# A change to a kernel

A Trainium2 kernel in Tile. Each change is traced through the code before it is run; then its result is given, and at the end why.

## The inputs

From the reference program:

~~~python
kernel_name = 'mk_xattn_seq_d1_seqx_r4_28c815'
~~~

The reference program's inputs, by name, type and shape:

~~~text
x: float32 [128, 128, 256]
ctx_1024: float32 [128, 128, 256]
L0_xattn_Wq: float32 [256, 256]
L0_xattn_bq: float32 [256]
L0_xattn_Wk: float32 [256, 256]
L0_xattn_bk: float32 [256]
L0_xattn_Wv: float32 [256, 256]
L0_xattn_bv: float32 [256]
L0_xattn_Wo: float32 [256, 256]
L0_xattn_bo: float32 [256]
L0_xattn_ln1_g: float32 [256]
L0_xattn_ln1_b: float32 [256]
L0_xattn_W1: float32 [256, 1024]
L0_xattn_b1: float32 [1024]
L0_xattn_W2: float32 [1024, 256]
L0_xattn_b2: float32 [256]
L0_xattn_ln2_g: float32 [256]
L0_xattn_ln2_b: float32 [256]
~~~

## The kernel

This version passes the check below. Parts that the changes do not touch are left out, as marked.

~~~python
from contextlib import ExitStack
import concourse.bass as bass
import concourse.tile as tile
from concourse import mybir
from concourse.masks import make_identity
from concourse._compat import with_exitstack
F32 = mybir.dt.float32
AF = mybir.ActivationFunctionType
ALU = mybir.AluOpType
AX = mybir.AxisListType
P = 128
NEG_INF = -1e30
LN_EPS = 1e-5
@with_exitstack
def tile_cross_attention_block(
    ctx: ExitStack,
    tc: tile.TileContext,
    x: bass.AP,
    c: bass.AP,
    Wq: bass.AP,
    Wk: bass.AP,
    Wv: bass.AP,
# ... lines 23 to 36 left out
):
    nc = tc.nc
    B, S, D = x.shape
    assert S == P
    DFF = W1.shape[1]
    H = 16
    DK = D // H
    KC = D // P
    FC = DFF // P
    TP = 2 * P
    NS = P // 32
    HH = H // 2
    NP = B // 2
    HP = P // 2
    QSCALE = 1.0 / DK ** 0.5
    ET = mybir.EngineType
# ... lines 53 to 55 left out
    const = ctx.enter_context(tc.tile_pool(name="const", bufs=1))
    loads = ctx.enter_context(tc.tile_pool(name="loads", bufs=3))
    proj = ctx.enter_context(tc.tile_pool(name="proj", bufs=2))
    soft = ctx.enter_context(tc.tile_pool(name="soft", bufs=1))
    ffn = ctx.enter_context(tc.tile_pool(name="ffn", bufs=2))
    small = ctx.enter_context(tc.tile_pool(name="small", bufs=2))
    dram = ctx.enter_context(
        tc.tile_pool(name="dram", bufs=2, space=bass.MemoryType.DRAM)
    )
    psum = ctx.enter_context(tc.tile_pool(name="psum", bufs=1, space=bass.MemoryType.PSUM))
    states = {}
    blocks_of, tokens_of = {}, {}
    def load(ps, both="xc"):
        n = len(ps)
        for which in both:
            src = x if which == "x" else c
            t = loads.tile(
                [P, KC, n * 2 * NS, 32], F32, tag=f"{which}b{n}", name=f"{which}b_{ps[0]}",
# ... lines 74 to 82 left out
    def load_tokens(g, us=slice(0, 4)):
        if g not in tokens_of:
            tokens_of[g] = loads.tile([P, 4, D], F32, tag="x", name=f"x_{g}", bufs=2)
        nc.sync.dma_start(
            tokens_of[g][:, us], x[4 * g + us.start : 4 * g + us.stop].rearrange("b p d -> p b d")
        )
    def weight(w, name):
        n = w.shape[0] // P
        t = const.tile([P, n, w.shape[1]], F32, tag=name, name=name)
        nc.sync.dma_start(t, w.rearrange("(k p) n -> p k n", p=P))
        return t
    def column(v, name):
        t = const.tile([P, v.shape[1]], F32, tag=name, name=name)
        nc.scalar.dma_start(t, v)
        return t
    def chunks(v, name):
        t = const.tile([P, KC], F32, tag=name, name=name)
        nc.scalar.dma_start(t, v.rearrange("o (k p) -> p (o k)", p=P))
        return t
    def row(v, name):
        t = const.tile([P, v.shape[1]], F32, tag=name, name=name)
        nc.sync.dma_start(t, v.to_broadcast([P, v.shape[1]]))
        return t
# ... lines 106 to 108 left out
    c_first = loads.tile([P, 4, D], F32, tag="cb2", name="c_first", bufs=2)
# ... lines 110 to 115 left out
    power = const.tile([P, 2, 1], F32, tag="power", name="power")
    nc.gpsimd.memset(power, -0.5)
    ident = const.tile([P, P], F32, tag="ident", name="ident")
    make_identity(nc, ident)
    table = const.tile([P, 2, 1], F32, tag="table", name="table")
# ... lines 121 to 137 left out
    be1b_r = const.tile([P, D], F32, tag="be1b_r", name="be1b_r")
    neg = const.tile([P, 2, HP], F32, tag="neg", name="neg")
# ... lines 140 to 145 left out
    one = const.tile([1, P], F32, tag="one", name="one")
    nc.gpsimd.memset(one, 1.0)
    half4 = const.tile([P, 2, NS], F32, tag="half4", name="half4")
    half = const.tile([P, 2], F32, tag="half", name="half")
# ... lines 150 to 161 left out
    for i in range(2):
        vz = const.tile([P, 2, HH, 4, DK], F32, tag=f"vz{i}", name=f"vz{i}")
        nc.gpsimd.memset(vz, 0.0)
        vzs.append(vz)
        vd = const.tile([P, 2, HH, 2, DK], F32, tag=f"vd{i}", name=f"vd{i}")
        nc.gpsimd.memset(vd, 0.0)
        vds.append(vd)
    cxT = const.tile([P, KC, 2, P], F32, tag="cxT", name="cxT")
    nc.gpsimd.memset(cxT, 0.0)
    bov_r = const.tile([P, D], F32, tag="bov_r", name="bov_r")
    turns = [0]
    def at_bank(i, name):
        return psum.tile([P, 512], F32, tag=f"b{i}", name=name)
    def empty(n):
        for _ in range(n):
            nc.tensor.nop(hint="pad", nofuse=True)
    def bank(name):
        turns[0] += 1
        return at_bank(4 + turns[0] % 4, name)
    def transposed(src, name):
        pt = bank(name)
        for k in range(KC):
            for s in range(2):
                at = (2 * k + s) * P
                nc.tensor.transpose(
                    pt[:, at : at + P], src[:, s, k * P : (k + 1) * P], ident
                )
        return pt
    def across(dst, src, name, queue):
        n = src.shape[2]
        mid = dram.tile([NS, NS, 32, n], F32, tag=name[: name.index("_")], name=name)
        for i in range(NS):
            queue.dma_start(
                mid[i].rearrange("j b n -> b j n"), src[32 * i : 32 * i + 32]
            )
        queue.dma_start(dst, mid.rearrange("i j b n -> (j b) i n"))
    def tokens(p, which):
        st = states.setdefault(p, {})
        st[which + "T"] = proj.tile([P, KC, TP], F32, tag=which + "T", name=f"{which}T_{p}")
        nc.vector.transpose(
            st[which + "T"], blocks_of.pop((which, p)).rearrange("p k u f -> p k (u f)")
        )
    def add_bo(p):
        st = states[p]
        st["xb"] = proj.tile([P, 2, D], F32, tag="xb", name=f"xb_{p}")
        nc.gpsimd.tensor_tensor(
            st["xb"], tokens_of[p // 2][:, p % 2 * 2 : p % 2 * 2 + 2], bov_r[:, None, :].to_broadcast([P, 2, D]), ALU.add
        )
    def project(w, src, ps):
        for m in range(KC):
            for k in range(KC):
                nc.tensor.matmul(
                    ps[:, m * TP : (m + 1) * TP], w[:, k, m * P : (m + 1) * P], src[:, k, :],
                    start=(k == 0), stop=(k == KC - 1),
                )
        return ps
    def queries(p):
        st = states[p]
        st["qT"] = proj.tile([P, KC, TP], F32, tag="qT", name=f"qT_{p}")
        pq = project(wq, st["xT"], at_bank(4, f"pq_{p}") if p > 3 else bank(f"pq_{p}"))
        for m in range(KC):
            nc.scalar.activation(
                st["qT"][:, m, :], pq[:, m * TP : (m + 1) * TP], AF.Identity,
                bias=bqs_c[:, m : m + 1], scale=QSCALE,
            )
    def keys(p):
        project_keys(p)
        copy_keys(p)
    def project_keys(p):
        st = states[p]
        st["kT"] = proj.tile([P, KC, 2, TP], F32, tag="kT", name=f"kT_{p}")
        st["pk"] = project(wk, st["cT"], at_bank(0, f"pk_{p}") if p > 3 else bank(f"pk_{p}"))
    def copy_keys(p):
        st = states[p]
        pk = st.pop("pk")
        for m in range(KC):
            for e in range(2):
                nc.scalar.activation(
                    st["kT"][:, m, e, :], pk[:, m * TP : (m + 1) * TP], AF.Identity,
                    bias=bkh[:, m, e : e + 1], scale=half[:, e : e + 1],
                )
    def values(p):
        st = states[p]
        pv = st["pv"] = at_bank(4 if p == NP - 1 else 1, f"pv_{p}") if p > 3 else bank(f"pv_{p}")
        for s in range(2):
            for k in range(KC):
                nc.tensor.matmul(
                    pv[:, s * D : (s + 1) * D], st["cT"][:, k, s * P : (s + 1) * P], wv[:, k, :],
                    start=(k == 0), stop=(k == KC - 1),
                )
    def values_out(p):
        spread_values(p)
        stack_values(p)
    def spread_values(p):
        st = states[p]
        pv = st["pv"]
        st["vz"], st["vd"] = vzs[p % 2], vds[p % 2]
        for s in range(2):
            nc.scalar.copy(
                st["vz"][:, s, :, 0:4:3, :],
                pv[:, s * D : (s + 1) * D].rearrange("p (r e d) -> p r e d", e=2, d=DK),
            )
    def stack_values(p):
        st = states[p]
        pv = st.pop("pv")
        for e in range(2):
            nc.scalar.copy(
                st["vd"][e * HP : (e + 1) * HP, :, :, e, :].rearrange("p s r d -> p (s r) d"),
                pv[:HP].rearrange("p (u e d) -> p u e d", e=2, d=DK)[:, :, e, :],
            )
    def wide(name):
        return soft.tile([P, NS * (H + HH) * 32], F32, tag="wide", name=name, bufs=4)
    def room(p, hi):
        st = states[p]
        if "sm" not in st:
            st["sm"] = wide(f"sm_{p}")
        at = H * P if not hi else 0
        n = P if hi else HP
        st["sm", hi] = st["sm"][:, at : at + H * n].rearrange("p (h j) -> p h j", j=n)
        st["nmx", hi] = small.tile([P, H], F32, tag=f"nmx{hi}", name=f"nmx{hi}_{p}")
    def scores(p, hi):
        st = states[p]
        n = P if hi else HP
        sps = [at_bank(r, f"pss{hi}_{p}_{r}") for r in range(NS)]
        for m in range(KC):
            for s in range(2):
                first = s * P
                for r in range(NS):
                    strip = slice(32 * r, 32 * r + 32)
                    nc.tensor.matmul(
# ... lines 292 to 295 left out
                        st["kT"][strip, m, :, first : first + n],
                        start=True, stop=True,
                    )
        st["sps", hi] = sps
        room(p, hi)
    def scores_both(p):
        st = states[p]
        for hi in range(2):
            st["sps", hi] = [
                at_bank(r if hi else (6, 7, 4, 5)[r], f"pss{hi}_{p}_{r}") for r in range(NS)
            ]
            room(p, hi)
        one, two = (0, 1), (2, 3)
        for strips, hi, m in (
            (two, 0, 0), (one, 1, 0), (two, 0, 1), (one, 1, 1),
            (two, 1, 0), (two, 1, 1), (one, 0, 0), (one, 0, 1),
        ):
            n = P if hi else HP
            for s in range(2):
                for r in strips:
                    strip, first = slice(32 * r, 32 * r + 32), s * P
                    nc.tensor.matmul(
                        st["sps", hi][r][
                            s * HP : (s + 1) * HP, m * 2 * n : (m + 1) * 2 * n
                        ].rearrange("p (e j) -> p e j", e=2),
                        st["qT"][strip, m, first + hi * HP : first + hi * HP + HP],
                        st["kT"][strip, m, :, first : first + n],
                        start=True, stop=True,
                    )
    def mask(p, hi, rs):
        st = states[p]
        n = P if hi else HP
        no = neg.rearrange("p u j -> p (u j)") if hi else neg[:, 1, :]
        for r in rs:
            nc.vector.tensor_tensor(
                st["sm", hi][:, 4 * r : 4 * r + 4, :],
                st["sps", hi][r][:, : 4 * n].rearrange("p (n j) -> p n j", j=n),
                no[:, None, :].to_broadcast([P, 4, n]),
                ALU.add,
            )
    def maximum(p, hi, part):
        st = states[p]
        n = P if hi else HP
        sm, nmx = st["sm", hi], st["nmx", hi]
        nc.vector.tensor_reduce(nmx[:, part], sm[:, part, :], AX.X, ALU.max, negate=True)
        nc.gpsimd.tensor_tensor(
            sm[:, part, :], sm[:, part, :],
            nmx[:, part, None].to_broadcast([P, part.stop - part.start, n]), ALU.add,
        )
    def exponential(p, hi, part):
        sm = states[p]["sm", hi]
        nc.scalar.activation(sm[:, part, :], sm[:, part, :], AF.Exp)
    ALL, ONE, TWO = slice(0, H), slice(0, HH), slice(HH, H)
    def sums(p, hi, part):
        st = states[p]
        sm = st["sm", hi]
        n = sm.shape[2]
        rs = small.tile([P, H], F32, tag=f"rs{hi}", name=f"rs{hi}_{p}_{part.start}")
        if ("su", hi) in st:
            su, rs = st["su", hi][:, part], rs[:, part]
        else:
            su = small.tile([P, H], F32, tag=f"su{hi}", name=f"su{hi}_{p}_{part.start}")
            su, rs = su[:, part], rs[:, part]
            nc.vector.tensor_reduce(su, sm[:, part, :], AX.X, ALU.add)
        nc.vector.reciprocal(rs, su)
        nc.gpsimd.tensor_tensor(
            sm[:, part, :], sm[:, part, :],
            rs[:, :, None].to_broadcast([P, part.stop - part.start, n]), ALU.mult,
        )
    def turn(p, hi, t):
        st = states[p]
        if "tb" not in st:
            st["tb"] = wide(f"tb_{p}").rearrange("p (j n) -> p j n", j=NS)
        at = (t if hi else 2) * 256
        nc.vector.transpose(
            st["tb"][:, :, at : at + 256].rearrange("p j (n a) -> p n j a", a=32),
            st["sm", hi].rearrange("p h j -> p (h j)")[:, t * 1024 : (t + 1) * 1024].rearrange(
                "p (n j a) -> p n j a", j=NS, a=32
            ),
        )
    def bring(p, queue, which):
        st = states[p]
        if "pT" not in st:
            pT = st["pT whole"] = wide(f"pT_{p}").rearrange("p (i n) -> p i n", i=NS)
            st["pT"] = pT.rearrange("p i (n a) -> p i n a", a=32)
        for u in which:
            i, j = u // NS, u % NS
            queue.dma_start(
                st["pT whole"][32 * j : 32 * j + 32, i, :], st["tb"][32 * i : 32 * i + 32, j, :]
            )
    def turn_on_pe(p, hi, ts):
        st = states[p]
        sm = st["sm", hi].rearrange("p h j -> p (h j)")
        if "pT" not in st:
            pT = wide(f"pT_{p}").rearrange("p (i n) -> p i n", i=NS)
            st["pT"] = pT.rearrange("p i (n a) -> p i n a", a=32)
        for t in ts:
            pt = bank(f"ptp{hi}_{p}_{t}")
            for i in range(4):
                at = (4 * t + i) * P
                nc.tensor.transpose(pt[:, i * P : (i + 1) * P], sm[:, at : at + P], ident)
            n = 4 * t if hi else H + 4 * t
            nc.scalar.copy(
                st["pT"][:, :, n : n + 4, :].rearrange("p i n a -> p n i a"),
                pt.rearrange("p (n i a) -> p n i a", i=NS, a=32),
            )
    def weigh(p):
        st = states[p]
        pT = st.pop("pT")
        pc = at_bank(7, f"pc_{p}") if p > 1 else bank(f"pc_{p}")
        for m in range(KC):
            for s in range(2):
                at = (m * 2 + s) * P
                for j in range(NS):
                    nc.tensor.matmul(
                        pc[32 * j : 32 * j + 32, at : at + HP],
                        st["vd"][:, s, 4 * m + j].rearrange("p e d -> p (e d)"),
                        pT[:, 2 * s : 2 * s + 2, H + 2 * j + m, :],
                        start=True, stop=True,
                    )
            for s in range(2):
                at = (m * 2 + s) * P
                for e in range(2):
                    for j in range(NS):
                        nc.tensor.matmul(
                            pc[32 * j : 32 * j + 32, at + HP : at + P],
                            st["vz"][:, s, 4 * m + j, 2 * e : 2 * e + 2, :].rearrange(
                                "p e d -> p (e d)"
                            ),
                            pT[:, 2 * s : 2 * s + 2, 4 * j + 2 * m + e, :],
                            start=(e == 0), stop=(e == 1),
                        )
        st["pc"] = pc
    def context(p):
        pc = states[p].pop("pc").rearrange("p (u i) -> p u i", i=P)
        nc.scalar.copy(cxT.rearrange("p m s i -> p (m s) i")[:, :, 1:], pc[:, :, 1:])
    def attention_out(p):
        st = states[p]
        po = st["po"] = at_bank(5, f"po_{p}") if p > 1 else bank(f"po_{p}")
        for s in range(2):
            for k in range(KC):
                nc.tensor.matmul(
                    po[:, s * D : (s + 1) * D], cxT[:, k, s, :], wo[:, k, :],
                    start=(k == 0), stop=(k == KC - 1),
                )
    def stats(p, t, i):
        st = states[p]
        mv = st["mv", i] = small.tile([P, 2, 2], F32, tag=f"mv{i}", name=f"mv{i}_{p}")
        for s in range(2):
            bs = small.tile([P, 6], F32, tag="bs", name=f"bs{i}_{p}_{s}", bufs=4)
            nc.vector.bn_stats(bs, t[:, s])
            nc.vector.bn_aggr(mv[:, s], bs)
    def deviation(p, i):
        st = states[p]
        ve = small.tile([P, 2, 1], F32, tag=f"ve{i}", name=f"ve{i}_{p}")
        sd = st["sd", i] = small.tile([P, 2, 1], F32, tag=f"sd{i}", name=f"sd{i}_{p}")
        nc.gpsimd.tensor_scalar(ve, st["mv", i][:, :, 1:2], LN_EPS, None, ALU.add)
        nc.gpsimd.tensor_tensor(sd, ve, power, ALU.pow)
    def attention_sum(p):
        st = states[p]
        t1 = st["t1"] = ffn.tile([P, 2, D], F32, tag="t1", name=f"t1_{p}")
        nc.vector.tensor_tensor(
            t1, st.pop("po").rearrange("p (s d) -> p s d", s=2), st.pop("xb"), ALU.add
        )
    def attention_stats(p):
        stats(p, states[p]["t1"], 1)
        deviation(p, 1)
    def norm1(p):
        st = states[p]
        x1 = st["x1"] = ffn.tile([P, 2, D], F32, tag="x1", name=f"x1_{p}")
        t1, mv, sd = st.pop("t1"), st.pop(("mv", 1)), st.pop(("sd", 1))
        for s in range(2):
            if p != 1:
                nc.scalar.activation(
                    x1[:, s], t1[:, s], AF.Identity, bias=st["nb", 1][:, s], scale=sd[:, s]
                )
                continue
            nc.vector.tensor_scalar(
                x1[:, s], t1[:, s], mv[:, s, 0:1], sd[:, s], ALU.subtract, ALU.mult
            )
    def residual1(p, engine=nc.gpsimd):
        st = states[p]
        x1b = st["x1b"] = ffn.tile([P, 2, D], F32, tag="x1b", name=f"x1b_{p}", bufs=3)
        engine.tensor_tensor(
            x1b, st["x1"], g1_r[:, None, :].to_broadcast([P, 2, D]), ALU.mult
        )
        engine.tensor_tensor(
            x1b, x1b, be1b_r[:, None, :].to_broadcast([P, 2, D]), ALU.add
        )
    def shift(p, i):
        st = states[p]
        nb = st["nb", i] = small.tile([P, 2, 1], F32, tag=f"nb{i}", name=f"nb{i}_{p}")
        for s in range(2):
            nc.gpsimd.tensor_scalar(
                nb[:, s], st["mv", i][:, s, 0:1], st["sd", i][:, s], -1.0, ALU.mult, ALU.mult
            )
    def scale_and_shift(p):
        st = states[p]
        deviation(p, 2)
        shift(p, 2)
    def norm2(p):
        st = states[p]
        t2, sd, nb = st["t2"], st["sd", 2], st["nb", 2]
        for s in range(2):
            nc.scalar.activation(
                t2[:, s], t2[:, s], AF.Identity, bias=nb[:, s], scale=sd[:, s]
            )
    def finish(p):
        t2 = states[p]["t2"]
        nc.gpsimd.tensor_tensor(t2, t2, g2_r[:, None, :].to_broadcast([P, 2, D]), ALU.mult)
        nc.gpsimd.tensor_tensor(t2, t2, be2_r[:, None, :].to_broadcast([P, 2, D]), ALU.add)
    def norm_alone(t2, mean, sd):
        nc.vector.scalar_tensor_tensor(t2, t2, mean, g2_r, ALU.subtract, ALU.mult)
        nc.vector.scalar_tensor_tensor(t2, t2, sd, be2_r, ALU.mult, ALU.add)
    def store(p):
        nc.sync.dma_start(
            out[2 * p : 2 * p + 2].rearrange("b p d -> p b d"), states.pop(p)["t2"]
        )
    b1e_c = const.tile([P, FC], F32, tag="b1e_c", name="b1e_c")
    b1s = const.tile([P, DFF // NS], F32, tag="b1s", name="b1s")
    def fold_norm1():
        ps = bank("ps_b1")
        n = DFF // NS
        for k in range(KC):
            for j in range(NS):
                nc.tensor.matmul(
                    ps[32 * j : 32 * j + 1, :n].rearrange("o (p u) -> o p u", p=P),
                    be1_c[:, k : k + 1],
                    w1[:, k, j * n : (j + 1) * n].rearrange("d (u p) -> d p u", p=P),
                    start=(k == 0), stop=(k == KC - 1),
                )
        for j in range(NS):
            at = slice(32 * j, 32 * j + 1)
            nc.scalar.copy(b1s[at], ps[at, :n])
    def add_b1():
        for j in range(NS):
            nc.sync.dma_start(
                b1e_c[:, 2 * j : 2 * j + 2],
                b1s[32 * j : 32 * j + 1].rearrange("o (p u) -> o p u", p=P),
            )
    def scale_w1():
        for k in range(KC):
            nc.scalar.activation(
                w1[:, k, :], w1[:, k, :], AF.Identity, bias=0.0, scale=g1_c[:, k : k + 1]
            )
    def fold_values():
        ps = bank("ps_bv")
        for k in range(KC):
            nc.tensor.matmul(
                ps[:, :D], bvw[:, k, :], wo[:, k, :], start=(k == 0), stop=False
            )
        nc.tensor.matmul(ps[:, :D], one, bo_r[0:1], start=False, stop=True)
        return ps
    def add_values(ps):
        nc.scalar.copy(bov_r, ps[:, :D])
    def turn_x1(p, queue=nc.sync):
        st = states[p]
        tb = ffn.tile([P, NS, 4 * 32], F32, tag="tbx", name=f"tbx_{p}")
        nc.vector.transpose(
            tb.rearrange("p j (u a) -> p u j a", a=32),
            st["x1"].rearrange("p s (k j a) -> p (s k) j a", k=KC, a=32),
        )
        x1T = ffn.tile([P, NS, 4 * 32], F32, tag="x1T", name=f"x1T_{p}")
        across(x1T, tb, f"x1t_{p}", queue)
        st["x1T"] = x1T.rearrange("p i (s k a) -> p s i k a", s=2, k=KC)
    def turn_x1_on_pe(p):
        st = states[p]
        x1T = ffn.tile([P, NS, 4 * 32], F32, tag="x1T", name=f"x1T_{p}")
# ... lines 564 to 567 left out
        for k in range(KC):
            if p == 0:
# ... lines 570 to 572 left out
                )
            else:
                nc.scalar.copy(st["x1T"][:, :, :, k, :], pt[:, k])
    def hidden(p, fs, between=None, banks=(2, 3, 4, 0)):
        st = states[p]
        if fs[0] == 0:
            st["hT"] = ffn.tile([P, FC, TP], F32, tag="hT", name=f"hT_{p}", bufs=1)
        for f in fs[::2]:
            if p == 0:
                ph = bank(f"ph_{p}_{f}")
            else:
                ph = at_bank(banks[f // 2], f"ph_{p}_{f}")
            for i in range(2):
                for k in range(KC):
                    nc.tensor.matmul(
                        ph[:, i * TP : (i + 1) * TP].rearrange("p (s i a) -> p s i a", s=2, a=32),
                        w1[:, k, (f + i) * P : (f + i + 1) * P], st["x1T"][:, :, :, k, :],
                        start=(k == 0), stop=(k == KC - 1),
                    )
                    if p == 1:
                        empty(3 if f else 2)
            for i in range(2):
                nc.scalar.activation(
                    st["hT"][:, f + i, :], ph[:, i * TP : (i + 1) * TP], AF.Relu,
                    bias=(b1e_c if p else b1_c)[:, f + i : f + i + 1], scale=1.0,
                )
            if between:
                between(f)
    def second(p, s, fs=range(FC), pad=0):
        st = states[p]
        if s == 0 and fs[0] == 0:
            st["py"] = at_bank(6, f"py_{p}")
        for f in fs:
            nc.tensor.matmul(
                st["py"][:, s * D : (s + 1) * D], st["hT"][:, f, s * P : (s + 1) * P],
                w2[:, f, :], start=(f == 0), stop=(f == FC - 1),
            )
            for _ in range(pad):
                nc.tensor.nop(hint="pad", nofuse=True)
    def second_sum(p):
        st = states[p]
        t2 = st["t2"] = ffn.tile([P, 2, D], F32, tag="t2", name=f"t2_{p}")
        nc.vector.tensor_tensor(
            t2, st.pop("py").rearrange("p (s d) -> p s d", s=2), st.pop("x1b"), ALU.add
        )
    def mask_high(p, rs):
        st = states[p]
        for r in rs:
            ps = st["sps", 1][r].rearrange("p (n j) -> p n j", j=P)
            nc.vector.tensor_tensor(
                ps[:, :, HP:], ps[:, :, HP:], neg[:, 1, None, :].to_broadcast([P, 4, HP]), ALU.add
            )
        for r in rs:
            nc.vector.tensor_reduce(
                st["nmx", 1][:, 4 * r : 4 * r + 4],
                st["sps", 1][r].rearrange("p (n j) -> p n j", j=P), AX.X, ALU.max, negate=True,
            )
    def low_maximum(p):
        st = states[p]
        nc.vector.tensor_reduce(st["nmx", 0], st["sm", 0], AX.X, ALU.max, negate=True)
    def exponential_by_head(p, hi, heads, summed=False):
        st = states[p]
        if summed and ("su", hi) not in st:
            st["su", hi] = small.tile([P, H], F32, tag=f"sa{hi}", name=f"sa{hi}_{p}")
        sm, nmx = st["sm", hi], st["nmx", hi]
        for h in heads:
            src = st["sps", 1][h // 4][:, h % 4 * P : h % 4 * P + P] if hi else sm[:, h, :]
            nc.scalar.activation(sm[:, h, :], src, AF.Exp, bias=nmx[:, h : h + 1], scale=1.0, **(
                {"accum_out": st["su", hi][:, h : h + 1]} if summed else {}
            ))
    wt = const.tile([P, 4, FC // 2, P], F32, tag="wt", name="wt")
    def combine_w2():
        w = w2.rearrange("p (k e) (h d) -> p e h k d", e=2, h=2)
        nc.gpsimd.tensor_tensor(wt[:, 0], w[:, 0, 1], w[:, 0, 0], ALU.subtract)
        nc.gpsimd.tensor_tensor(wt[:, 1], w[:, 1, 1], wt[:, 0], ALU.subtract)
        nc.gpsimd.tensor_tensor(wt[:, 2], w[:, 1, 1], w[:, 0, 1], ALU.subtract)
        nc.gpsimd.tensor_tensor(wt[:, 3], w[:, 1, 0], wt[:, 1], ALU.subtract)
    def combine_hidden(p, engines):
        st = states[p]
        h = st["hT"].rearrange("p (k e) (s t) -> p e s k t", e=2, s=2)
        hs = st["hS"] = ffn.tile([P, 4, FC // 2, P], F32, tag="hS", name=f"hS_{p}", bufs=1)
        one, two = engines
        one.tensor_tensor(hs[:, 0], h[:, 0, 1], h[:, 1, 1], ALU.add)
        two.tensor_tensor(hs[:, 2], h[:, 0, 0], h[:, 0, 1], ALU.subtract)
        one.tensor_tensor(hs[:, 1], hs[:, 0], h[:, 0, 0], ALU.subtract)
        two.tensor_tensor(hs[:, 3], h[:, 1, 0], hs[:, 1], ALU.subtract)
    def second_by_seven(p):
        st = states[p]
        hT, hs = st["hT"], st["hS"]
        py = st["py"] = at_bank(6, f"py_{p}")
        pz = st["pz"] = at_bank(7, f"pz_{p}")
        def product(out, left, right, after):
            for k in range(FC // 2):
                nc.tensor.matmul(
                    out, left(k), right(k), start=(k == 0), stop=(k == FC // 2 - 1)
                )
                empty(after // (FC // 2) + (after % (FC // 2) > k))
        def raw(e, s):
            return lambda k: hT[:, 2 * k + e, s * P : (s + 1) * P]
        def weights(e, h):
            return lambda k: w2[:, 2 * k + e, h * P : (h + 1) * P]
        product(py[:, :P], raw(0, 0), weights(0, 0), 7)
        product(pz[:, :P], raw(1, 0), weights(1, 0), 7)
        product(pz[:, 2 * P : 3 * P], raw(1, 1), lambda k: wt[:, 3, k], 7)
        product(py[:, 3 * P :], lambda k: hs[:, 0, k], lambda k: wt[:, 0, k], 7)
        product(py[:, 2 * P : 3 * P], lambda k: hs[:, 2, k], lambda k: wt[:, 2, k], 7)
        product(py[:, P : 2 * P], lambda k: hs[:, 1, k], lambda k: wt[:, 1, k], 7)
        product(pz[:, P : 2 * P], lambda k: hs[:, 3, k], weights(1, 1), 6)
    def sum_of_seven(p):
        st = states[p]
        t2 = st["t2"] = ffn.tile([P, 2, D], F32, tag="t2", name=f"t2_{p}")
        t = t2.rearrange("p s (h d) -> p (s h) d", h=2)
        py, pz = st.pop("py"), st.pop("pz")
        x1b = st.pop("x1b").rearrange("p s (h d) -> p (s h) d", h=2)
        def add(to, of, at):
            n = to.shape[1]
            nc.vector.tensor_tensor(
                to, of, py[:, None, at * P : (at + 1) * P].to_broadcast([P, n, P]), ALU.add
            )
        add(t, x1b, 0)
        add(t[:, 1:], t[:, 1:], 1)
        add(t[:, 2:], t[:, 2:], 2)
        add(t[:, 1::2], t[:, 1::2], 3)
        nc.vector.tensor_tensor(
            t[:, :3], t[:, :3], pz[:, : 3 * P].rearrange("p (n d) -> p n d", d=P), ALU.add
        )
    NI = 2
    w1t = const.tile([P, 4, NI, P], F32, tag="w1t", name="w1t")
    def combine_w1():
        w = w1.rearrange("p k (i e f) -> p k e i f", e=2, f=P)[:, :, :, :NI]
        nc.gpsimd.tensor_tensor(w1t[:, 0], w[:, 0, 1], w[:, 0, 0], ALU.subtract)
        nc.gpsimd.tensor_tensor(w1t[:, 1], w[:, 1, 1], w1t[:, 0], ALU.subtract)
        nc.gpsimd.tensor_tensor(w1t[:, 2], w[:, 1, 1], w[:, 0, 1], ALU.subtract)
        nc.gpsimd.tensor_tensor(w1t[:, 3], w[:, 1, 0], w1t[:, 1], ALU.subtract)
    def combine_normed(p):
        st = states[p]
        x1T = st["x1T"]
        xs = st["xS"] = ffn.tile([P, 4, NS, 32], F32, tag="xS", name=f"xS_{p}", bufs=1)
        nc.gpsimd.tensor_tensor(xs[:, 0], x1T[:, 1, :, 0, :], x1T[:, 1, :, 1, :], ALU.add)
        nc.gpsimd.tensor_tensor(xs[:, 2], x1T[:, 0, :, 0, :], x1T[:, 1, :, 0, :], ALU.subtract)
        nc.gpsimd.tensor_tensor(xs[:, 1], xs[:, 0], x1T[:, 0, :, 0, :], ALU.subtract)
        nc.gpsimd.tensor_tensor(xs[:, 3], x1T[:, 0, :, 1, :], xs[:, 1], ALU.subtract)
    class Hidden:
        WHERE = {1: (2, 0), 6: (2, 1), 7: (3, 0), 4: (3, 1), 2: (4, 0), 3: (4, 1), 5: (5, 0)}
        def __init__(self, p):
            st = states[p]
            self.p, self.x1T, self.xs = p, st["x1T"], st["xS"]
            self.hT = st["hT"] = ffn.tile([P, FC, TP], F32, tag="hT", name=f"hT_{p}", bufs=1)
            self.h = self.hT[:, : 2 * NI].rearrange("p (i e) (s t) -> p e s i t", e=2, s=2)
            self.banks, self.plains = {}, {}
        def of(self, which, n=1):
            at, n0 = self.WHERE[which]
            if at not in self.banks:
                self.banks[at] = at_bank(at, f"phs_{self.p}_{at}")
            return self.banks[at][:, n0 * NI * P : (n0 + n) * NI * P]
        def run(self, which):
            raw = lambda s, k: self.x1T[:, s, :, k, :]
            given = lambda k, e: lambda i: w1[:, k, (2 * i + e) * P : (2 * i + e + 1) * P]
            xs, ws = lambda i: self.xs[:, i], lambda n: (lambda i: w1t[:, n, i])
            right, left = {
                1: (raw(0, 0), given(0, 0)), 2: (raw(0, 1), given(1, 0)),
                3: (xs(3), given(1, 1)), 4: (raw(1, 1), ws(3)),
                5: (xs(0), ws(0)), 6: (xs(1), ws(1)), 7: (xs(2), ws(2)),
            }[which]
            ps = self.of(which)
            for i in range(NI):
                nc.tensor.matmul(
                    ps[:, i * P : (i + 1) * P].rearrange("p (n a) -> p n a", a=32),
                    left(i), right, start=True, stop=True,
                )
        def one(self, which):
            return self.of(which).rearrange("p (i t) -> p i t", i=NI)
        def keep(self):
            nc.scalar.copy(self.h[:, 0, 0], self.one(1))
        def u2(self):
            nc.vector.tensor_tensor(self.h[:, 1, 0], self.h[:, 0, 0], self.one(6), ALU.add)
        def u3(self):
            nc.vector.tensor_tensor(self.h[:, 1, 1], self.h[:, 1, 0], self.one(7), ALU.add)
            nc.vector.tensor_tensor(self.h[:, 0, 1], self.h[:, 1, 1], self.one(4), ALU.add)
        def rest(self):
            odd = self.hT[:, 1 : 2 * NI : 2].rearrange("p i (s t) -> p i s t", s=2)
            nc.vector.tensor_tensor(
                odd, odd, self.one(5)[:, :, None, :].to_broadcast([P, NI, 2, P]), ALU.add
            )
            low = self.h[:, :, 0]
            nc.vector.tensor_tensor(
                low, low, self.of(2, 2).rearrange("p (e i t) -> p e i t", e=2, i=NI), ALU.add
            )
        def relu(self, f):
            nc.scalar.activation(
                self.hT[:, f], self.plains.get(f, self.hT[:, f]), AF.Relu,
                bias=b1e_c[:, f : f + 1], scale=1.0,
            )
        def plain(self, fs, at):
            ps = at_bank(at, f"ph_{self.p}_{fs[0]}")
            for i, f in enumerate(fs):
                self.plains[f] = ps[:, i * TP : (i + 1) * TP]
                for k in range(KC):
                    nc.tensor.matmul(
                        self.plains[f].rearrange("p (s i a) -> p s i a", s=2, a=32),
                        w1[:, k, f * P : (f + 1) * P], self.x1T[:, :, :, k, :],
                        start=(k == 0), stop=(k == KC - 1),
                    )
    def second_half(p, s):
        st = states[p]
        py = at_bank(6, f"py_{p}_{s}")
        for f in range(FC):
            nc.tensor.matmul(
                py[:, :D], st["hT"][:, f, s * P : (s + 1) * P], w2[:, f, :],
                start=(f == 0), stop=(f == FC - 1),
            )
        if s == 0:
            st["t2"] = ffn.tile([P, 2, D], F32, tag="t2", name=f"t2_{p}")
        nc.vector.tensor_tensor(st["t2"][:, s], py[:, :D], st["x1b"][:, s], ALU.add)
    warm = bank("warm")
    for i in range(12):
        nc.tensor.transpose(warm[:, i % 4 * P : (i % 4 + 1) * P], ident, ident)
    states[0] = {}
    for which, first in (("c", c_first[:, 0:2]), ("x", tokens_of[0][:, 0:2])):
        st = states[0]
        st[which + "T"] = proj.tile([P, KC, TP], F32, tag=which + "T", name=f"{which}T_0")
        pt = transposed(first, f"pt{which}_0")
        nc.vector.tensor_copy(st[which + "T"].rearrange("p k i -> p (k i)"), pt)
    bkh = const.tile([P, KC, 2], F32, tag="bkh", name="bkh")
    for m in range(KC):
        nc.vector.tensor_scalar(bkh[:, m, :], half, bk_c[:, m : m + 1], None, ALU.mult)
    bqs_c = const.tile([P, KC], F32, tag="bqs_c", name="bqs_c")
    nc.vector.tensor_scalar(bqs_c, bq_c, QSCALE, None, ALU.mult)
    bvw = const.tile([P, KC, P], F32, tag="bvw", name="bvw")
    nc.vector.memset(bvw[:, :, 0:1], 0.0)
    nc.vector.tensor_copy(bvw[:, :, 1:], bv_c[:, :, None].to_broadcast([P, KC, P - 1]))
    st["kT"] = proj.tile([P, KC, 2, TP], F32, tag="kT", name="kT_0")
    for m in range(KC):
# ... lines 806 to 811 left out
        for e in range(2):
            if m == 0:
# ... lines 814 to 816 left out
                )
            else:
                nc.vector.tensor_scalar(
                    st["kT"][:, m, e, :], pk[:, :TP], half[:, e : e + 1],
                    bkh[:, m, e : e + 1], ALU.mult, ALU.add,
                )
    st["qT"] = proj.tile([P, KC, TP], F32, tag="qT", name="qT_0")
    for m in range(KC):
# ... lines 825 to 830 left out
        if m == 0:
# ... lines 832 to 834 left out
            )
        else:
            nc.vector.tensor_scalar(
                st["qT"][:, m, :], pq[:, :TP], QSCALE, bqs_c[:, m : m + 1],
                ALU.mult, ALU.add,
            )
    A, B = (0, 1), (2, 3)
    scores(0, 1)
    states[1] = {}
    for which, first in (("x", tokens_of[0][:, 2:4]), ("c", c_first[:, 2:4])):
        st = states[1]
        st[which + "T"] = proj.tile([P, KC, TP], F32, tag=which + "T", name=f"{which}T_1")
        pt = transposed(first, f"pt{which}_1")
        nc.scalar.copy(st[which + "T"].rearrange("p k i -> p (k i)"), pt)
    values(0)
    values_out(0)
    mask(0, 1, A)
    maximum(0, 1, ONE)
    mask(0, 1, B)
    maximum(0, 1, TWO)
    exponential(0, 1, ONE)
    queries(1)
    scores(0, 0)
    mask(0, 0, A)
    mask(0, 0, B)
    maximum(0, 0, ALL)
    exponential(0, 1, TWO)
    sums(0, 1, ONE)
    keys(1)
    sums(0, 1, TWO)
    exponential(0, 0, ALL)
    values(1)
    ps_bv = fold_values()
    sums(0, 0, ALL)
    scores(1, 1)
    mask(1, 1, A)
    maximum(1, 1, ONE)
    turn_on_pe(0, 1, range(2))
    add_values(ps_bv)
    values_out(1)
    turn_on_pe(0, 1, range(2, 4))
    mask(1, 1, B)
    maximum(1, 1, TWO)
    add_bo(0)
    turn_on_pe(0, 0, range(2))
    tokens(2, "x")
    scores(1, 0)
    exponential(1, 1, ONE)
    weigh(0)
    context(0)
    mask(1, 0, A)
    mask(1, 0, B)
    maximum(1, 0, ALL)
    tokens(2, "c")
    exponential(1, 1, TWO)
    queries(2)
    attention_out(0)
    sums(1, 1, ONE)
    attention_sum(0)
    attention_stats(0)
    shift(0, 1)
    exponential(1, 0, ALL)
    sums(1, 1, TWO)
    keys(2)
    norm1(0)
    sums(1, 0, ALL)
    nc.gpsimd.tensor_tensor(be1b_r, be1_r, b2_r, ALU.add)
    values(2)
    values_out(2)
    def load_ahead(p):
        if p % 2 == 0 and p + 4 < NP:
            load([p + 4, p + 5], "x")
        if p % 2 == 1:
            if p + 3 < NP:
                load([p + 3, p + 4], "c")
            if 3 < p < NP - 1:
                load_tokens((p + 1) // 2)
    def low_scores(p):
        scores(p, 0)
        mask(p, 0, A)
        mask(p, 0, B)
        maximum(p, 0, ALL)
    EVERY = range(NS * NS)
    def third():
        p = 2
        scores(p, 1)
        mask(p, 1, A)
        maximum(p, 1, ONE)
        turn_x1_on_pe(0)
        turn_on_pe(1, 1, range(2))
        fold_norm1()
        add_b1()
        hidden(0, range(FC // 4))
        mask(p, 1, B)
        maximum(p, 1, TWO)
        exponential(p, 1, ONE)
        low_scores(p)
        hidden(0, range(FC // 4, FC // 2))
        turn_on_pe(1, 1, range(2, 4))
        turn_on_pe(1, 0, range(2))
        hidden(0, range(FC // 2, 3 * FC // 4))
        tokens(3, "x")
        add_bo(1)
        sums(p, 1, ONE)
        exponential(p, 1, TWO)
        tokens(3, "c")
        load_ahead(2)
        load_tokens(2)
        exponential(p, 0, ALL)
        sums(p, 1, TWO)
        weigh(p - 1)
        context(p - 1)
        queries(p + 1)
        sums(p, 0, ALL)
        add_bo(2)
        turn(p, 1, 0)
        turn(p, 1, 1)
        attention_out(p - 1)
        attention_sum(p - 1)
        turn(p, 0, 0)
        bring(p, nc.sync, EVERY[:8])
        attention_stats(p - 1)
        tokens(p + 2, "x")
        tokens(p + 2, "c")
        keys(p + 1)
        norm1(p - 1)
        turn_x1(p - 1)
        values(p + 1)
        values_out(p + 1)
        add_bo(p + 1)
        residual1(0)
        residual1(p - 1)
        hidden(0, range(3 * FC // 4, FC), lambda f: bring(p, nc.scalar, EVERY[8:]))
    LATE_FIRST = (*EVERY[8:], *EVERY[:8])
    def fourth():
        p = 3
        load_ahead(p)
        scores(p, 1)
        mask(p, 1, A)
        maximum(p, 1, ONE)
        second(0, 0)
        mask(p, 1, B)
        maximum(p, 1, TWO)
        exponential(p, 1, ONE)
        second(0, 1)
        tokens(p + 2, "c")
        sums(p, 1, ONE)
        exponential(p, 1, TWO)
        second_sum(0)
        sums(p, 1, TWO)
        queries(p + 1)
        weigh(p - 1)
        context(p - 1)
        scores(p, 0)
        scale_w1()
        nc.gpsimd.tensor_tensor(b1e_c, b1e_c, b1_c, ALU.add)
        mask(p, 0, A)
        mask(p, 0, B)
        maximum(p, 0, ALL)
        exponential(p, 0, ALL)
        turn(p, 1, 0)
        turn(p, 1, 1)
        attention_out(p - 1)
        attention_sum(p - 1)
        attention_stats(p - 1)
        shift(p - 1, 1)
        sums(p, 0, ALL)
        tokens(p + 2, "x")
        keys(p + 1)
        hidden(1, range(FC), lambda f: norm1(p - 1) if f == 2 else None)
        turn_x1(p - 1)
        turn(p, 0, 0)
        bring(p, nc.sync, LATE_FIRST)
        stats(0, states[0]["t2"], 2)
        scale_and_shift(0)
        norm2(0)
    def fifth():
        p = 4
        load_ahead(p)
        scores_both(p)
        mask(p, 0, B)
        mask(p, 1, A)
        maximum(p, 1, ONE)
        queries(p + 1)
        mask(p, 1, B)
        maximum(p, 1, TWO)
        exponential(p, 1, ONE)
        mask(p, 0, A)
        maximum(p, 0, ALL)
        keys(p + 1)
        exponential(p, 1, TWO)
        values(p)
        values_out(p)
        sums(p, 1, ONE)
        exponential(p, 0, ALL)
        sums(p, 1, TWO)
        sums(p, 0, ALL)
        tokens(p + 2, "x")
        tokens(p + 2, "c")
        second(1, 0)
        second(1, 1)
        combine_w2()
        turn(p, 1, 0)
        turn(p, 1, 1)
        turn(p, 0, 0)
        bring(p, nc.sync, LATE_FIRST)
        hidden(2, range(FC // 2))
    ONES, TWOS = range(HH), range(HH, H)
    POOL_ALONE = (nc.gpsimd, nc.gpsimd)
    def fall_in(p):
        weigh(p - 2)
        context(p - 2)
        scores_both(p)
        second_sum(1)
        finish(0)
        store(0)
        add_bo(p - 1)
        residual1(2)
        load_ahead(p)
        mask(p, 0, B)
        mask_high(p, A)
        exponential_by_head(p, 1, ONES)
        mask_high(p, B)
        exponential_by_head(p, 1, TWOS)
        mask(p, 0, A)
        low_maximum(p)
        queries(p + 1)
        exponential_by_head(p, 0, ONES)
        attention_out(p - 2)
        attention_sum(p - 2)
        attention_stats(p - 2)
        shift(p - 2, 1)
        project_keys(p + 1)
        values(p)
        sums(p, 1, ONE)
        sums(p, 1, TWO)
        def between(f):
            if f == 4:
                exponential_by_head(p, 0, TWOS[:4])
        hidden(2, range(FC // 2, FC), between, (2, 3, 2, 3))
        exponential_by_head(p, 0, TWOS[4:])
        copy_keys(p + 1)
        values_out(p)
        norm1(p - 2)
        tokens(p + 2, "x")
        tokens(p + 2, "c")
        turn(p, 1, 0)
        sums(p, 0, ALL)
        turn(p, 1, 1)
        second_half(2, 0)
    def sixth(p):
        weigh(p - 2)
        context(p - 2)
        scores_both(p)
        add_bo(p - 1)
        combine_w1()
        mask(p, 0, B)
        turn_x1(p - 3)
        mask_high(p, A)
        exponential_by_head(p, 1, ONES)
        turn(p - 1, 0, 0)
        bring(p - 1, nc.sync, LATE_FIRST)
        load_ahead(p)
        mask_high(p, B)
        exponential_by_head(p, 1, TWOS)
        mask(p, 0, A)
        low_maximum(p)
        exponential_by_head(p, 0, range(H))
        queries(p + 1)
        attention_out(p - 2)
        attention_sum(p - 2)
        attention_stats(p - 2)
        shift(p - 2, 1)
        norm1(p - 2)
        keys(p + 1)
        values(p)
        sums(p, 1, ONE)
        sums(p, 1, TWO)
        sums(p, 0, ALL)
        turn_x1(p - 2)
        residual1(p - 3)
        second_half(2, 1)
        hidden(p - 3, range(FC), lambda f: values_out(p) if f == 2 else None)
        tokens(p + 2, "x")
        tokens(p + 2, "c")
        turn(p, 1, 0)
        stats(p - 5, states[p - 5]["t2"], 2)
        turn(p, 1, 1)
        turn(p, 0, 0)
        scale_and_shift(p - 5)
        bring(p, nc.sync, LATE_FIRST)
        stats(p - 4, states[p - 4]["t2"], 2)
        scale_and_shift(p - 4)
    def step(p):
        last = p == NP - 1
        weigh(p - 2)
        context(p - 2)
        scores_both(p)
        if p == 7:
            norm2(p - 6)
        combine_hidden(p - 4, POOL_ALONE)
        if p == 7:
            finish(p - 6)
            store(p - 6)
        add_bo(p - 1)
        combine_normed(p - 3)
        load_ahead(p)
        mask(p, 0, B)
        if last:
            mask(p, 0, A)
        mask_high(p, A)
        exponential_by_head(p, 1, ONES, True)
        mask_high(p, B)
        exponential_by_head(p, 1, TWOS, True)
        if not last:
            mask(p, 0, A)
        low_maximum(p)
        exponential_by_head(p, 0, range(H), True)
        if not last:
            queries(p + 1)
        attention_out(p - 2)
        attention_sum(p - 2)
        attention_stats(p - 2)
        shift(p - 2, 1)
        norm1(p - 2)
        if not last:
            keys(p + 1)
        values(p)
        sums(p, 1, ONE)
        sums(p, 1, TWO)
        if p + 2 < NP:
            tokens(p + 2, "x")
            tokens(p + 2, "c")
        if p > 7:
            stats(p - 5, states[p - 5]["t2"], 2)
            scale_and_shift(p - 5)
        turn(p, 1, 0)
        second_by_seven(p - 4)
        sums(p, 0, ALL)
        residual1(p - 3)
        sum_of_seven(p - 4)
        turn_x1(p - 2)
        spread_values(p)
        h = Hidden(p - 3)
        h.run(1)
        h.run(6)
        h.keep()
        stack_values(p)
        h.u2()
        h.run(7)
        h.run(4)
        h.u3()
        h.run(2)
        h.run(3)
        h.run(5)
        h.rest()
        norm2(p - 5)
        h.plain([4], 0)
        h.relu(4)
        h.plain([5], 1)
        h.relu(5)
        h.plain([6], 2)
        h.relu(6)
        turn(p, 1, 1)
        h.plain([7], 0)
        h.relu(7)
        for f in range(2 * NI):
            h.relu(f)
        turn(p, 0, 0)
        bring(p, nc.sync, LATE_FIRST[: len(EVERY) // (1 + last)])
        finish(p - 5)
        store(p - 5)
        if last:
            stats(p - 4, states[p - 4]["t2"], 2)
            scale_and_shift(p - 4)
    third()
    fourth()
    fifth()
    fall_in(5)
    sixth(6)
    for p in range(7, NP):
        step(p)
    VECTOR_ALONE = (nc.vector, nc.vector)
    def behind(p):
        weigh(p)
        context(p)
        if p == NP - 2:
            bring(p + 1, nc.scalar, LATE_FIRST[len(EVERY) // 2 :])
        combine_hidden(p - 2, VECTOR_ALONE)
        norm2(p - 3)
        finish(p - 3)
        store(p - 3)
        second_by_seven(p - 2)
        attention_out(p)
        attention_sum(p)
        attention_stats(p)
        shift(p, 1)
        residual1(p - 1)
        sum_of_seven(p - 2)
        stats(p - 2, states[p - 2]["t2"], 2)
        scale_and_shift(p - 2)
        hidden(p - 1, range(FC), lambda f: norm1(p) if f == 0 else None)
        turn_x1(p)
    p = NP - 1
    add_bo(p)
    behind(p - 1)
    behind(p)
    combine_hidden(p - 1, VECTOR_ALONE)
    second_by_seven(p - 1)
    residual1(p, nc.vector)
    sum_of_seven(p - 1)
    hidden(p, range(FC), lambda f: norm2(p - 2) if f == 0 else None)
    finish(p - 2)
    store(p - 2)
    stats(p - 1, states[p - 1]["t2"], 2)
    deviation(p - 1, 2)
    for s in range(2):
        norm_alone(states[p - 1]["t2"][:, s], states[p - 1]["mv", 2][:, s, 0:1], states[p - 1]["sd", 2][:, s])
    store(p - 1)
    st = states[NP - 1]
    t2 = ffn.tile([P, 2, D], F32, tag="t2", name="t2_last")
    for s in range(2):
        py = at_bank(6 + s, f"py_last_{s}")
        for f in range(FC):
            nc.tensor.matmul(
                py[:, :D], st["hT"][:, f, s * P : (s + 1) * P], w2[:, f, :],
                start=(f == 0), stop=(f == FC - 1),
            )
        nc.vector.tensor_tensor(t2[:, s], py[:, :D], st["x1b"][:, s], ALU.add)
        bs = small.tile([P, 6], F32, tag="bs", name=f"bs_last_{s}", bufs=4)
        mv = small.tile([P, 2], F32, tag="mvl", name=f"mv_last_{s}")
        nc.vector.bn_stats(bs, t2[:, s])
        nc.vector.bn_aggr(mv, bs)
        sd = small.tile([P, 1], F32, tag="sdl", name=f"sd_last_{s}")
        nc.vector.tensor_scalar(sd, mv[:, 1:2], LN_EPS, None, ALU.add)
        nc.gpsimd.tensor_tensor(sd, sd, power[:, 0], ALU.pow)
        norm_alone(t2[:, s], mv[:, 0:1], sd)
        nc.sync.dma_start(out[2 * NP - 2 + s], t2[:, s])
_PLAIN = ["x", "ctx_1024", "L0_xattn_Wq", "L0_xattn_Wk", "L0_xattn_Wv", "L0_xattn_Wo", "L0_xattn_W1", "L0_xattn_W2"]
_COLUMNS = ["L0_xattn_bq", "L0_xattn_bk", "L0_xattn_b1"]
_ROWS = ["L0_xattn_bv", "L0_xattn_bo", "L0_xattn_b2", "L0_xattn_ln1_g", "L0_xattn_ln1_b", "L0_xattn_ln2_g", "L0_xattn_ln2_b"]
_OUTS = [((128, 128, 256), "float32")]
def kernel(**inputs):
# ... lines 1278 to 1284 left out
    for name in _PLAIN + _COLUMNS + _ROWS:
# ... lines 1286 to 1292 left out
        args.append(nc.dram_tensor(f"in_{name}_dram", a.shape, _mybir.dt.from_np(a.dtype), kind="ExternalInput").ap())
    for i, (shape, dtype) in enumerate(_OUTS):
        dt = _mybir.dt.from_np(_np.dtype(dtype))
        args.append(nc.dram_tensor(f"out_{i}_dram", shape, dt, kind="ExternalOutput").ap())
# ... lines 1297 to 1302 left out
~~~

## The check

Each version is built for the chip and then run in the instruction-level simulator with its race detector on. The run must end, and the outputs must be finite and agree with the reference within bounds. A version can fail by a data race, a semaphore race, a deadlock, NaN or inf, wrong values, a read of memory that it has not written, or a refusal by the build. The simulator fills memory that was never written with NaN and refuses most reads of bytes that still belong to an earlier tile. Tile gives a tile its slot at its first write; tiles of one tag take their slots in the order in which the code first writes them, while other ready work may be reordered; a deadlock over slots is found when the kernel is built.

## Change 1, to the kernel above

~~~diff
--- before.py
+++ after.py
@@ -499,6 +499,13 @@
         for s in range(2):
             nc.scalar.activation(
                 t2[:, s], t2[:, s], AF.Identity, bias=nb[:, s], scale=sd[:, s]
+            )
+    def norm2_by_vector(p):
+        st = states[p]
+        t2, mv, sd = st["t2"], st["mv", 2], st["sd", 2]
+        for s in range(2):
+            nc.vector.tensor_scalar(
+                t2[:, s], t2[:, s], mv[:, s, 0:1], sd[:, s], ALU.subtract, ALU.mult
             )
     def finish(p):
         t2 = states[p]["t2"]
@@ -1087,7 +1094,9 @@
         context(p - 2)
         scores_both(p)
         add_bo(p - 1)
+        stats(p - 5, states[p - 5]["t2"], 2)
         combine_w1()
+        scale_and_shift(p - 5)
         mask(p, 0, B)
         turn_x1(p - 3)
         mask_high(p, A)
@@ -1095,6 +1104,9 @@
         turn(p - 1, 0, 0)
         bring(p - 1, nc.sync, LATE_FIRST)
         load_ahead(p)
+        norm2(p - 5)
+        finish(p - 5)
+        store(p - 5)
         mask_high(p, B)
         exponential_by_head(p, 1, TWOS)
         mask(p, 0, A)
@@ -1118,63 +1130,10 @@
         tokens(p + 2, "x")
         tokens(p + 2, "c")
         turn(p, 1, 0)
-        stats(p - 5, states[p - 5]["t2"], 2)
         turn(p, 1, 1)
         turn(p, 0, 0)
-        scale_and_shift(p - 5)
         bring(p, nc.sync, LATE_FIRST)
-        stats(p - 4, states[p - 4]["t2"], 2)
-        scale_and_shift(p - 4)
-    def step(p):
-        last = p == NP - 1
-        weigh(p - 2)
-        context(p - 2)
-        scores_both(p)
-        if p == 7:
-            norm2(p - 6)
-        combine_hidden(p - 4, POOL_ALONE)
-        if p == 7:
-            finish(p - 6)
-            store(p - 6)
-        add_bo(p - 1)
-        combine_normed(p - 3)
-        load_ahead(p)
-        mask(p, 0, B)
-        if last:
-            mask(p, 0, A)
-        mask_high(p, A)
-        exponential_by_head(p, 1, ONES, True)
-        mask_high(p, B)
-        exponential_by_head(p, 1, TWOS, True)
-        if not last:
-            mask(p, 0, A)
-        low_maximum(p)
-        exponential_by_head(p, 0, range(H), True)
-        if not last:
-            queries(p + 1)
-        attention_out(p - 2)
-        attention_sum(p - 2)
-        attention_stats(p - 2)
-        shift(p - 2, 1)
-        norm1(p - 2)
-        if not last:
-            keys(p + 1)
-        values(p)
-        sums(p, 1, ONE)
-        sums(p, 1, TWO)
-        if p + 2 < NP:
-            tokens(p + 2, "x")
-            tokens(p + 2, "c")
-        if p > 7:
-            stats(p - 5, states[p - 5]["t2"], 2)
-            scale_and_shift(p - 5)
-        turn(p, 1, 0)
-        second_by_seven(p - 4)
-        sums(p, 0, ALL)
-        residual1(p - 3)
-        sum_of_seven(p - 4)
-        turn_x1(p - 2)
-        spread_values(p)
+    def hidden_by_seven(p):
         h = Hidden(p - 3)
         h.run(1)
         h.run(6)
@@ -1200,6 +1159,70 @@
         h.relu(7)
         for f in range(2 * NI):
             h.relu(f)
+    def step(p):
+        last = p == NP - 1
+        weigh(p - 2)
+        context(p - 2)
+        scores_both(p)
+        combine_hidden(p - 4, POOL_ALONE)
+        add_bo(p - 1)
+        if not last:
+            combine_normed(p - 3)
+            load_ahead(p)
+        mask(p, 0, B)
+        if last:
+            mask(p, 0, A)
+        mask_high(p, A)
+        exponential_by_head(p, 1, ONES, True)
+        mask_high(p, B)
+        exponential_by_head(p, 1, TWOS, True)
+        if not last:
+            mask(p, 0, A)
+        low_maximum(p)
+        if not last:
+            exponential_by_head(p, 0, range(H), True)
+            queries(p + 1)
+        attention_out(p - 2)
+        attention_sum(p - 2)
+        attention_stats(p - 2)
+        shift(p - 2, 1)
+        if last:
+            values(p)
+            values_out(p)
+            stats(p - 5, states[p - 5]["t2"], 2)
+            deviation(p - 5, 2)
+            norm1(p - 2)
+            exponential_by_head(p, 0, range(H), True)
+        else:
+            norm1(p - 2)
+            keys(p + 1)
+            values(p)
+        sums(p, 1, ONE)
+        sums(p, 1, TWO)
+        if p + 2 < NP:
+            tokens(p + 2, "x")
+            tokens(p + 2, "c")
+        if last:
+            norm2_by_vector(p - 5)
+            turn_x1(p - 2)
+        else:
+            stats(p - 5, states[p - 5]["t2"], 2)
+            scale_and_shift(p - 5)
+        turn(p, 1, 0)
+        second_by_seven(p - 4)
+        if not last:
+            sums(p, 0, ALL)
+        residual1(p - 3)
+        sum_of_seven(p - 4)
+        if last:
+            sums(p, 0, ALL)
+        if not last:
+            turn_x1(p - 2)
+            spread_values(p)
+            hidden_by_seven(p)
+        else:
+            turn(p, 1, 1)
+            hidden(p - 3, range(FC))
         turn(p, 0, 0)
         bring(p, nc.sync, LATE_FIRST[: len(EVERY) // (1 + last)])
         finish(p - 5)
~~~

### Trace

1. The diff, hunk by hunk.
- New `norm2_by_vector(p)`: DVE `tensor_scalar` on `t2[:, s]`, shape [128, 256], in place, scalars `mv[:, s, 0:1]` and `sd[:, s]`.
- `sixth`: `stats(p - 5, ...)` and `scale_and_shift(p - 5)` move to the front, around `combine_w1()`. They touch tags mv2, ve2, sd2, nb2, bs.
- `sixth`: `norm2(p - 5)`, `finish(p - 5)`, `store(p - 5)` are added after `load_ahead(p)`; the tail's stats for p-5 and p-4 go.
- `step`'s Hidden section becomes `hidden_by_seven(p)`; its unshown middle lines are unchanged.
- `step` is rewritten: the `p == 7` branches and `p > 7` guard go. The last trip takes another path with `values_out`, `norm2_by_vector`, `turn(p, 1, 1)` and `hidden(p - 3, range(FC))`, PSUM banks 2, 3, 4, 0.

2. Trip counts. The output shape (128, 128, 256) gives B=128, D=256, NP=64, KC=2. With `ET` aside, H=16 and HH=8. `for p in range(7, NP)` runs step for 7 to 63, and `last` is true only at 63. FC=8 follows from `Hidden` plus plains 4 to 7, and `hidden` with four banks.

3. Is every pair normalised exactly once? Pair 0 is normalised in `fourth` and finished in `fall_in`. Pair 1 now has its stats, shift, norm2, finish and store in `sixth(6)`. Pair 2 gets stats in step 7, where the guard `if p > 7` is gone, then `norm2(p - 5)` inside `hidden_by_seven`. A middle step, p=30, serves pair 25 once. Step 63 serves pair 58 through `stats`, `deviation`, `norm2_by_vector`, `finish`, `store`. The remaining `if last` tail does stats for 59, and `behind(62)` begins with `norm2(59)`. No pair is skipped or repeated.

4. Pair 1 in `sixth`: is t2_1 written by then? `second_sum(1)` in `fall_in(5)` writes both halves. `states.pop(1)` now happens in step 6; do later lines index `states[1]`? The rest of `sixth` uses 2, 3, 4, 6, 7 and 8; step 7 uses p-5=2 and upward. The old step-7 uses of p-6 were removed with it, so nothing looks up the popped entry.

5. Pair 2 in step 7: `second_half(2, 0)` in `fall_in` creates t2_2 and writes s=0; `second_half(2, 1)` in `sixth` writes s=1. `stats(2, states[2]["t2"], 2)` comes after both in the code.

6. t2 slots, two of them. t2_2 takes t2_0's slot after `store(0)`, which precedes it in `fall_in`. t2_3 is first written by `sum_of_seven(3)` in step 7 and needs t2_1's slot; `store(1)` now sits even earlier. At step 63, t2_59 needs the slot of t2_57, stored at the end of step 62, while t2_58 is live. Every release precedes its claim in code order.

7. What exactly does `hidden_by_seven` hold? The hunk ends at `h.run(6)` and the next begins at `h.relu(7)`. Between lie `h.keep()`, `stack_values(p)`, the runs, `norm2(p - 5)`, the plains and `turn(p, 1, 1)`. A non-last step thus still makes `turn(p, 1, 1)`, the second half of the values and norm2. `spread_values(p)` precedes the call, as `stack_values` pops `pv`. The last step does not call it and supplies each replacement: `values_out(p)`, `turn(p, 1, 1)`, `norm2_by_vector`. The name `h` is local and its pair is `p - 3` from the parameter.

8. The operands of `norm2_by_vector`. mv2 is [128, 2, 2], so `mv[:, s, 0:1]` is [128, 1]; sd2 is [128, 2, 1], so `sd[:, s]` is [128, 1]. Both are F32, and the Trainium skill on the Vector engine requires two pointer scalars to share a dtype. `norm1`'s p=1 branch has the same arithmetic, (t - mean)·sd. Could the in-place 2-port mode damage data? The skill's hazard concerns partial overlap, where one port writes what another still has to read. Here input and output addresses are identical, so each element is read before its own position is written.

9. Who writes mv2_58 and sd2_58? `stats(58)` and `deviation(58, 2)` in the last branch, before `norm2_by_vector(58)`. nb2_58 is never made; is it read? Only `norm2` reads nb2, and it is not called for 58. For 59, `scale_and_shift` makes it.

10. PSUM in step 63. pc_61 is in b7; `context(61)` reads it before scores. `scores_both` takes 6, 7, 4, 5 low and 0 to 3 high. Both low masks are now issued before `values(63)` in b4 and po_61 in b5. `values_out(63)` reads pv_63 directly afterwards. Then py/pz_59 take b6, b7; `hidden(60)` takes b2, b3, b4, b0. Is b4 released? Its reader `values_out` is earlier. b0, b2, b3 end with `exponential_by_head(p, 1, ...)`. No claim waits on a later instruction, and Tile orders same-bank accesses by two engines.

11. Does postponing `exponential_by_head(p, 0, ..., True)` break its data? It reads `sm` in SBUF and nmx0 from `low_maximum`, both earlier; it creates the `("su", 0)` that `sums(p, 0, ALL)` finds later. `turn(p, 0, 0)` follows sums. `turn(p, 1, 1)` follows `sums(p, 1, TWO)`. tb_63 is therefore complete for both `bring` halves.

12. `hidden(60)` needs x1T_60: `turn_x1(60)` ran in step 62. Does turning 61 first steal it? x1T has two slots; x1T_61 replaces x1T_59, whose last reader was step 62's Hidden(59). hT has one slot: hT_59's readers `combine_hidden(59)` and `second_by_seven(59)` precede `hidden(60)`. The layout [P, FC, TP] with (s i a) columns is what `combine_hidden(60)` in `behind(62)` takes, as hT_3 from `sixth` was in step 7. `combine_normed(60)` is skipped, and only `Hidden` reads xS.

13. vz/vd of index 1: `values_out(63)` overwrites what `weigh(61)` read at the top of the same step. `weigh(62)` uses index 0. The overwrite is a tracked ordering, with no lost values.

14. x1 and residuals: `norm1(61)` writes into x1_59's slot, whose last reader is `residual1(59)` in step 62. It still precedes `turn_x1(61)`. Skipped `load_ahead(63)` does nothing anyway: 63+3<64 and 63<63 are both false.

15. Sync queue: `store(1)` in `sixth` waits for GpSimd's `finish(1)`, which depends only on earlier work. Later brings queue behind it without a cycle. No new tile or tag grows a pool.

16. Weighing: no fault emerged. The omitted lines of kernel, load and scores do not bear on the moved code. The riskiest new access is `norm2_by_vector(58)` with its missing shift; `deviation(p - 5, 2)` and the mv2 tile close it. Next is `hidden(60)` on bank 4, closed by the earlier `values_out(p)`. The forecast is a pass.

Verdict before the run: it passes the check (chance of passing: 92 in 100).

### Result

The version passed the check. It also gave the right result on a Trainium2 chip.

## Why change 1 passed

A near version deadlocked:

~~~text
DeadlockException: Deadlock detected!
Tile t2_3_2298 (needed by I-2299, InstTensorTensor from kernel.py::696) is waiting for a slot of tag 't2' of pool 'ffn' (bufs=2); all of that tag's slots are held by t2_1_1491, t2_2_1649.
Tile ph_4_6_2352 (needed by I-2353, InstMatmult from kernel.py::778) is waiting for a slot of tag 'b2' of pool 'psum' (bufs=1); all of that tag's slots are held by phs_4_2_2316.
If the tiles on a line above must be live at the same time, raise bufs= for their tag or give some of them another tag.
  line 1301, in kernel: with _tile.TileContext(nc) as tc:
~~~

From that version to this one:

~~~diff
--- before.py
+++ after.py
@@ -1095,5 +1095,7 @@
         scores_both(p)
         add_bo(p - 1)
+        stats(p - 5, states[p - 5]["t2"], 2)
         combine_w1()
+        scale_and_shift(p - 5)
         mask(p, 0, B)
         turn_x1(p - 3)
@@ -1103,4 +1105,7 @@
         bring(p - 1, nc.sync, LATE_FIRST)
         load_ahead(p)
+        norm2(p - 5)
+        finish(p - 5)
+        store(p - 5)
         mask_high(p, B)
         exponential_by_head(p, 1, TWOS)
@@ -1126,55 +1131,8 @@
         tokens(p + 2, "c")
         turn(p, 1, 0)
-        stats(p - 5, states[p - 5]["t2"], 2)
         turn(p, 1, 1)
         turn(p, 0, 0)
-        deviation(p - 5, 2)
         bring(p, nc.sync, LATE_FIRST)
-    def step(p):
-        last = p == NP - 1
-        weigh(p - 2)
-        context(p - 2)
-        scores_both(p)
-        combine_hidden(p - 4, POOL_ALONE)
-        add_bo(p - 1)
-        combine_normed(p - 3)
-        load_ahead(p)
-        mask(p, 0, B)
-        if last:
-            mask(p, 0, A)
-        mask_high(p, A)
-        exponential_by_head(p, 1, ONES, True)
-        mask_high(p, B)
-        exponential_by_head(p, 1, TWOS, True)
-        if not last:
-            mask(p, 0, A)
-        low_maximum(p)
-        exponential_by_head(p, 0, range(H), True)
-        if not last:
-            queries(p + 1)
-        attention_out(p - 2)
-        attention_sum(p - 2)
-        attention_stats(p - 2)
-        shift(p - 2, 1)
-        norm1(p - 2)
-        if not last:
-            keys(p + 1)
-        values(p)
-        sums(p, 1, ONE)
-        sums(p, 1, TWO)
-        if p + 2 < NP:
-            tokens(p + 2, "x")
-            tokens(p + 2, "c")
-        if p == 7:
-            norm2_by_vector(p - 6)
-        stats(p - 5, states[p - 5]["t2"], 2)
-        scale_and_shift(p - 5)
-        turn(p, 1, 0)
-        second_by_seven(p - 4)
-        sums(p, 0, ALL)
-        residual1(p - 3)
-        sum_of_seven(p - 4)
-        turn_x1(p - 2)
-        spread_values(p)
+    def hidden_by_seven(p):
         h = Hidden(p - 3)
         h.run(1)
@@ -1202,9 +1160,70 @@
         for f in range(2 * NI):
             h.relu(f)
+    def step(p):
+        last = p == NP - 1
+        weigh(p - 2)
+        context(p - 2)
+        scores_both(p)
+        combine_hidden(p - 4, POOL_ALONE)
+        add_bo(p - 1)
+        if not last:
+            combine_normed(p - 3)
+            load_ahead(p)
+        mask(p, 0, B)
+        if last:
+            mask(p, 0, A)
+        mask_high(p, A)
+        exponential_by_head(p, 1, ONES, True)
+        mask_high(p, B)
+        exponential_by_head(p, 1, TWOS, True)
+        if not last:
+            mask(p, 0, A)
+        low_maximum(p)
+        if not last:
+            exponential_by_head(p, 0, range(H), True)
+            queries(p + 1)
+        attention_out(p - 2)
+        attention_sum(p - 2)
+        attention_stats(p - 2)
+        shift(p - 2, 1)
+        if last:
+            values(p)
+            values_out(p)
+            stats(p - 5, states[p - 5]["t2"], 2)
+            deviation(p - 5, 2)
+            norm1(p - 2)
+            exponential_by_head(p, 0, range(H), True)
+        else:
+            norm1(p - 2)
+            keys(p + 1)
+            values(p)
+        sums(p, 1, ONE)
+        sums(p, 1, TWO)
+        if p + 2 < NP:
+            tokens(p + 2, "x")
+            tokens(p + 2, "c")
+        if last:
+            norm2_by_vector(p - 5)
+            turn_x1(p - 2)
+        else:
+            stats(p - 5, states[p - 5]["t2"], 2)
+            scale_and_shift(p - 5)
+        turn(p, 1, 0)
+        second_by_seven(p - 4)
+        if not last:
+            sums(p, 0, ALL)
+        residual1(p - 3)
+        sum_of_seven(p - 4)
+        if last:
+            sums(p, 0, ALL)
+        if not last:
+            turn_x1(p - 2)
+            spread_values(p)
+            hidden_by_seven(p)
+        else:
+            turn(p, 1, 1)
+            hidden(p - 3, range(FC))
         turn(p, 0, 0)
         bring(p, nc.sync, LATE_FIRST[: len(EVERY) // (1 + last)])
-        if p == 7:
-            finish(p - 6)
-            store(p - 6)
         finish(p - 5)
         store(p - 5)
~~~

The tightest resource is tag `t2`, whose pool `ffn` has `bufs=2`. In step 7, `sum_of_seven(3)` first writes t2_3 while t2_2 is live until its own store, so t2_1 must be given back first. The line that ensures it is `store(p - 5)` in `sixth(6)`, after `norm2(p - 5)` and `finish(p - 5)`; the stats of pair 1 also move to the front of `sixth`.

In the near version step 7 ran `norm2_by_vector(p - 6)` before `sum_of_seven(p - 4)`, but left `finish(p - 6)` and `store(p - 6)` at its end, after `bring(p, nc.sync, ...)`. The message names that claim: t2_3 waits while t2_1 and t2_2 hold both slots. A likely full cycle: `store(1)` sits on the sync queue behind `bring(7)`, which needs the Vector transposes `turn(7, 1, 1)` and `turn(7, 0, 0)`, and these sit behind `sum_of_seven(3)`. The b2 line fits as a consequence: ph_4_6 waits for phs_4_2, whose Vector read in `u2` also comes after t2_3.

The deciding rule, from the message and the code: the instruction that frees a slot must not depend on the first write that waits for it. The kernel before the change kept it with `store(p - 6)` early in step 7.

The trace in hindsight. Step 6 decided it: two `t2` slots, t2_3 claimed in step 7, `store(1)` already issued in `sixth`. Step 15 supported it by placing the store ahead of the later brings. Step 3 is false where it says "`behind(62)` begins with `norm2(59)`": it begins with `weigh(62)`, then `context(62)`, the `bring` of 63 and `combine_hidden(60)`; `norm2(59)` follows these. The conclusion there stands. The chip's right result settles the in-place doubt of step 8 for these operands, and the value doubts about pair 58 and `hidden(60)`. FC=8 in step 2 was inferred, and `add_b1` with its two columns for each of four strips agrees.

To carry over. When a final normalisation and store move across steps, check for a two-slot tag that the old tile's store does not depend on the third tile's first write, for example, as likely in the near version, by queuing behind transfers that need work after that write.
